# A change to a kernel

A Trainium2 kernel in raw Bass. Each change is traced through the code before it is run; then its result is given, and at the end why.

## The inputs

From the reference program:

~~~python
kernel_name = 'mk_metaformer_d1_conv_nchw1024_r4_504821'
~~~

The reference program's inputs, by name, type and shape:

~~~text
x: float32 [8, 256, 16, 16]
L0_conv_w1: float32 [8, 8]
L0_conv_b1: float32 [8]
L0_conv_gn_gamma: float32 [8]
L0_conv_gn_beta: float32 [8]
L0_conv_w_dw: float32 [8, 1, 3, 3]
L0_conv_b_dw: float32 [8]
L0_conv_w_pw: float32 [8, 8]
L0_conv_b_pw: float32 [8]
L0_conv_w_fp: float32 [8, 8]
L0_conv_b_fp: float32 [8]
L0_ffn_Wg: float32 [256, 8]
L0_ffn_W1: float32 [8, 256, 1024]
L0_ffn_b1: float32 [8, 1024]
L0_ffn_W2: float32 [8, 1024, 256]
L0_ffn_b2: float32 [8, 256]
~~~

## The kernel

This version passes the check below. Parts that the changes do not touch are left out, as marked.

~~~python
from contextlib import ExitStack
import numpy as np
import concourse.bass as bass
from concourse import mybir
ALU = mybir.AluOpType
ACT = mybir.ActivationFunctionType
AX_X = mybir.AxisListType.X
F32 = mybir.dt.float32
F16 = mybir.dt.float16
I32 = mybir.dt.int32
U32 = mybir.dt.uint32
P = 128
B, C, H, W = 8, 256, 16, 16
PX = H * W
NTOK = B * PX
NBLK = NTOK // P
CG = 8
HALVES = C // P
NT = B * HALVES
PAD = H + 2
KW = W // 2 + 1
NF = H * KW
NMIX = 2 * NF + H + W
TAPS = 3
E, F, TOP_K = 8, 1024, 2
DC, FC = C // P, F // P
SLOTS_MOST = NTOK * TOP_K
TILES = SLOTS_MOST // P + E - 1
TCOL = TILES + 1
TROWS = NTOK + P
EPS_C, EPS_G = 1e-6, 1e-5
XS, WS, HS, GS = 64.0, 256.0, 16.0, 16384.0
LOW = -3e38
PIECE = DC * F
EXPERT = 4 * PIECE
EARLY = 4
NSTG = 2
POOL_SPLITS = (0, 2, 4, 6, 8, 12)
DVE_SPLITS = tuple(n for n in range(2 * E) if n not in POOL_SPLITS)
UNROLL = 4
LEAD = 3
PEELED = 4
ROUNDS = (TILES - PEELED - 1) // UNROLL
TINY = 1e-30
def _columns(widths):
    at, out = 0, {}
    for name, n in widths:
        out[name] = slice(at, at + n)
        at += n
    return out, at
CONST, NCONST = _columns([("ident", P), ("blocks", P), ("resize", H), ("own", CG),
# ... lines 52 to 54 left out
PAR, NPAR = _columns([("w1", CG), ("wpw", CG), ("wdw", 9), ("b1", 1), ("gamma", 1), ("beta", 1),
                      ("bdw", 1), ("bpw", 1), ("bfp", 1), ("betarow", CG), ("wfp", CG * CG),
                      ("bpwrow", P), ("wg", HALVES * E), ("b1e", E * FC)])
def build(nc, x_tok, x_chan, const, const16, params, w1, w2, b2, out):
    with ExitStack() as ctx:
        def sb(name, shape, dt=F32):
            return ctx.enter_context(nc.sbuf_tensor(name, shape, dt))
        def sem(name):
            return ctx.enter_context(nc.semaphore(name))
        xn_rows = nc.dram_tensor("xn_rows", [TROWS, 2 * C], F16, kind="Internal").ap()
        wt = sb("wt", [P, E * EXPERT + NSTG * 2 * PIECE], F16)
        late = wt[:, EARLY * EXPERT:].bitcast(F32)
        stg = late[:, 2 * (E - EARLY) * PIECE:].rearrange("p (s n) -> p s n", n=PIECE)
        xln_tok = late[:, 0:NBLK * C].rearrange("p (k c) -> p k c", c=C)
        x_cm = late[:, 0:NT * PX].rearrange("p (t n) -> p t n", n=PX)
# ... lines 70 to 88 left out
        def view(at, n, dt=F32):
            v = fb[:, at:at + n]
            return v if dt is F32 else v.bitcast(dt)
# ... lines 92 to 113 left out
        eps_c, eps_g = eps[:, 0:1], eps[:, 1:2]
# ... lines 115 to 120 left out
        wgc = sb("wgc", [P, HALVES, E])
# ... lines 122 to 137 left out
        tmv = sb("tmv", [P, NBLK, 2])
        trs = sb("trs", [P, NBLK])
# ... lines 140 to 146 left out
        slot = sb("slot", [P, NBLK, E])
# ... lines 148 to 159 left out
        ps = ctx.enter_context(nc.psum_tensor("ps", [P, 8, 512], F32))
        QB, WB = [6, 7], [0, 1]
        xT_ps = ps[:, 0, 0:256].bitcast(F16)
        def h_ps(s):
            return ps[:, 1 + 2 * s:3 + 2 * s, :].rearrange("p b n -> p (b n)")
        def y_ps(s):
            return ps[:, 5 + s, :]
        const_in = sem("const_in")
        x_in = [sem(f"x_in{i}") for i in range(4)]
        stg_in = [sem(f"stg_in{i}") for i in range(NSTG)]
        raw_in = [sem(f"raw_in{i}") for i in range(2 * (E - EARLY))]
        b2_in = sem("b2_in")
        b2_step = sem("b2_step")
        xcm_in = sem("xcm_in")
        spare_set = sem("spare_set")
        t_out = sem("t_out")
        xn_out = [sem(f"xn_out{i}") for i in range(2)]
        hi_done = sem("hi_done")
        scaled_done = sem("scaled_done")
        pool_lo = sem("pool_lo")
        dve_lo = sem("dve_lo")
        dve_step = sem("dve_step")
        pad_zero = sem("pad_zero")
# ... lines 183 to 188 left out
        var_t = sem("var_t")
        dev_t = sem("dev_t")
# ... lines 191 to 196 left out
        fm_done = sem("fm_done")
# ... lines 198 to 212 left out
        z_done = sem("z_done")
        zt_done = sem("zt_done")
        t_done = sem("t_done")
        xn_done = sem("xn_done")
        xhi_done = sem("xhi_done")
        xlo_done = sem("xlo_done")
        logit_mm = sem("logit_mm")
# ... lines 220 to 226 left out
        b2_done = sem("b2_done")
# ... lines 228 to 242 left out
        def wpiece(n, part):
            at = (n // 2) * EXPERT
            if n % 2 == 0:
                return wt[:, at + part * PIECE:at + (part + 1) * PIECE]
            return wt[:, at + 2 * PIECE:at + EXPERT].rearrange("p (f v d) -> p f v d", f=FC, v=2)[:, :, part, :]
        def raw(n):
            k = n - 2 * EARLY
            return stg[:, n % NSTG, :] if k < 0 else late[:, (k + NSTG) * PIECE:(k + NSTG + 1) * PIECE]
        def wait_lo(engine, n):
            if n in POOL_SPLITS:
                engine.wait_ge(pool_lo, POOL_SPLITS.index(n) + 1)
            else:
                engine.wait_ge(dve_lo, DVE_SPLITS.index(n) + 1)
        def slot_of(u):
            return u if u < 4 else u % 2
        def staged(n):
            return raw(n) if n % 2 == 0 else raw(n).rearrange("p (f d) -> p f d", f=FC)
        w1_dram = w1.rearrange("e (c p) f -> e p c f", p=P)
        w2_dram = w2.rearrange("e (c p) d -> e p c d", p=P)
        out_rows = out[0:NTOK, :].rearrange("(k p) c -> p k c", p=P)
# ... lines 263 to 267 left out
        def moe(engine, step):
            for n in range(PEELED):
                step(0, n)
            with engine.Fori(0, ROUNDS) as j:
                for n in range(PEELED, PEELED + UNROLL):
                    step(j, n)
            for n in range(PEELED + UNROLL * ROUNDS, TILES):
                step(0, n)
        block = ctx.enter_context(nc.Block())
        @block.sync
        def _(sp):
            sp.dma_start(x_t := xt[:, 0:4, :], x_dram[:, 0:4, :]).then_inc(x_in[0], 16)
            sp.dma_start(par[:, :], params).then_inc(const_in, 16)
            sp.dma_start(cst[:, :], const).then_inc(const_in, 16)
            sp.dma_start(c16[:, :], const16).then_inc(const_in, 16)
            for q in range(1, 4):
                sp.dma_start(xt[:, 4 * q:4 * q + 4, :], x_dram[:, 4 * q:4 * q + 4, :]).then_inc(x_in[q], 16)
            for row in (0, 32):
                sp.dma_start(b2f[row:row + 1, :], b2).then_inc(b2_in, 16)
            sp.wait_ge(b2_zero, 2)
            sp.dma_start(xn_rows[NTOK:TROWS, :], zrow).then_inc(spare_set, 16)
            sp.dma_start(out[NTOK:TROWS, :], zrow.bitcast(F32)).then_inc(spare_set, 16)
            def load(n, arrived):
                src = (w1_dram if n % 2 == 0 else w2_dram)[n // 2]
                dst = raw(n).rearrange("p (c f) -> p c f", c=DC if n % 2 == 0 else FC)
                sp.dma_start(dst, src).then_inc(arrived, 16)
            def free(n):
                sp.wait_ge(hi_done, n + 1)
                wait_lo(sp, n)
            def load_after(n):
                free(n - NSTG)
                load(n, stg_in[n % NSTG])
            for n in range(NSTG):
                load(n, stg_in[n])
            load_after(2)
            sp.wait_ge(dft_done, NT)
            sp.wait_ge(tr_done, B)
            sp.dma_start(x_cm, x_chan.rearrange("b (a p) n -> p (b a) n", p=P)).then_inc(xcm_in, 16)
            load_after(3)
            load_after(4)
            def rows_out(b):
                sp.wait_ge(xhi_done, 2 * b + 2)
                sp.wait_ge(xlo_done, 2 * b + 2)
                sp.dma_start(xn_dram[:, 2 * b:2 * b + 2, :], xrow[:, b % 2]).then_inc(xn_out[b % 2], 16)
            for b in range(B):
                sp.wait_ge(t_done, b + 1)
                sp.dma_start(out_rows[:, 2 * b:2 * b + 2, :], xt[:, 2 * b:2 * b + 2, :]).then_inc(t_out, 16)
                if b < 3:
                    load_after(5 + b)
                elif b < 7:
                    rows_out(b - 3)
            sp.wait_ge(logit_mm, 1)
            for n in range(2 * EARLY, 2 * E):
                if n >= 2 * E - NSTG:
                    free(n - 2 * (E - EARLY))
                load(n, raw_in[n - 2 * EARLY])
            for b in range(4, B):
                rows_out(b)
        @block.gpsimd
        def _(pool):
            nc.gpsimd.memset(late[:, NBLK * C:NBLK * C + NT * PAD * PAD], 0.0).then_inc(pad_zero, 1)
            nc.gpsimd.memset(b2c[:, :], 0.0).then_inc(b2_zero, 1)
            nc.gpsimd.memset(zrow, 0.0).then_inc(b2_zero, 1)
            nc.gpsimd.memset(fb[:, 1824:2848], 0.0)
            nc.gpsimd.memset(fb[:, 0:1024], 0.0).then_inc(pad_zero, 1)
            g = nc.gpsimd
            pool.wait_ge(pad_zero, 2)
            pool.wait_ge(b2_step, 2)
            g.tensor_tensor(out=b2c[32:33, :], in0=b2f[32:33, :], in1=b2hi[32:33, :], op=ALU.subtract)\
                .then_inc(b2_done, 1)
            def split_lo(n):
                if n == 0:
                    pool.wait_ge(b2_done, 1)
                pool.wait_ge(scaled_done, POOL_SPLITS.index(n) + 1)
                g.tensor_tensor(out=wpiece(n, 1), in0=staged(n), in1=wpiece(n, 0), op=ALU.subtract)\
                    .then_inc(pool_lo, 1)
            def rows_lo(b):
                for k in (2 * b, 2 * b + 1):
                    pool.wait_ge(xhi_done, k + 1)
                    g.tensor_tensor(out=xrow[:, b % 2, k % 2, C:2 * C], in0=xn[:, k % 2, :],
                                    in1=xrow[:, b % 2, k % 2, 0:C], op=ALU.subtract).then_inc(xlo_done, 1)
            split_lo(0)
            for t in range(NT):
                pool.wait_ge(gate_sig, t // CG + 1)
                if t == 0:
                    pool.wait_ge(tr_copied, B)
                g.tensor_tensor(
                    out=gated[:, t].rearrange("p (h w) -> p h w", w=W), in0=xln_pad[:, t, 1:1 + H, 1:1 + W],
                    in1=sg[:, t, 0:H].unsqueeze(2).broadcast_to([P, H, W]), op=ALU.mult).then_inc(gate_row, 1)
            for u in range(NT // 2):
                if u == 0:
                    pool.wait_ge(fm_done, 1)
                if u >= 2:
                    pool.wait_ge(map_done, u - 1)
                for s in range(2):
                    t = 2 * u + s
                    g.tensor_tensor(
                        out=rf[:, u % 2, s * PX:(s + 1) * PX].rearrange("p (i j) -> p i j", j=W),
                        in0=cc("resize").unsqueeze(2).broadcast_to([P, H, W]),
                        in1=fm[:, t, :].unsqueeze(1).broadcast_to([P, H, W]), op=ALU.mult).then_inc(rf_done, 1)
                if u in (1, 3):
                    split_lo({1: 2, 3: 4}[u])
                if u >= 6:
                    rows_lo(u - 6)
            rows_lo(2)
            split_lo(6)
            for b in range(3, 6):
                rows_lo(b)
            split_lo(8)
            rows_lo(6)
            rows_lo(7)
            split_lo(12)
            pool.wait_ge(table_done, 1)
            pool.wait_ge(spare_set, 32)
            pool.wait_ge(t_out, 16 * B)
            for s in range(2):
                pool.wait_ge(xn_out[s], 16 * (B // 2))
            def gather(j, n):
                i, g = UNROLL * j + n, n % UNROLL
                if n >= UNROLL:
                    pool.wait_ge(xT_mm, i - (UNROLL - 1))
                copied, count = (gather_index, i - (UNROLL - 1)) if n >= UNROLL else (first_index, n + 1)
                nc.gpsimd.tensor_copy(idxc[:, g:g + 1], idx[:, bass.ds(i, 1)]).then_inc(copied, 1)
                pool.wait_ge(table_done, 1)
                pool.wait_ge(copied, count)
                nc.gpsimd.indirect_dma_start(
                    out=xg[:, g, :], out_offset=None, in_=xn_rows,
                    in_offset=bass.IndirectOffsetOnAxis(ap=idxc[:, g:g + 1].bitcast(U32), axis=0),
                ).then_inc(g_in[g], 16)
# ... lines 397 to 409 left out
            def step(j, n):
                if n >= LEAD:
                    add(j, n - LEAD)
                if not isinstance(j, int) or n + LEAD < TILES:
                    gather(j, n + LEAD)
# ... lines 415 to 417 left out
            for n in range(TILES - LEAD, TILES):
                add(0, n)
            pool.wait_ge(add_out, 16 * TILES)
        @block.scalar
        def _(act):
            pieces = [0]
            def split_hi():
                n = pieces[0]
                pieces[0] += 1
                if n < 2 * EARLY:
                    act.wait_ge(stg_in[n % NSTG], 16 * (n // NSTG + 1))
                else:
                    act.wait_ge(raw_in[n - 2 * EARLY], 16)
                k = n - 2 * EARLY
                if k >= NSTG:
                    wait_lo(act, n - NSTG)
                elif k >= 0:
                    act.wait_ge(logit_mm, 1)
                    act.wait_ge(zt_done, B)
                nc.scalar.activation(wpiece(n, 0), staged(n), ACT.Copy, scale=WS).then_inc(hi_done, 1)
                if n in POOL_SPLITS:
                    act.wait_ge(hi_done, n + 1)
                    nc.scalar.activation(raw(n), raw(n), ACT.Copy, scale=WS).then_inc(scaled_done, 1)
            def deviation(dst, var, eps, done):
                nc.scalar.activation(dst, var, ACT.Sqrt, bias=eps[:, 0:1]).then_inc(done, 1)
            act.wait_ge(eps_set, 1)
            for b in range(2):
# ... lines 445 to 449 left out
            for b in range(B):
# ... lines 451 to 462 left out
                if b == 1:
                    act.wait_ge(b2_in, 32)
                    act.wait_ge(b2_zero, 2)
                    nc.scalar.activation(b2c[0:1, :], b2f[0:1, :], ACT.Copy, scale=WS)
                    nc.scalar.activation(b2hi[32:33, :], b2f[32:33, :], ACT.Copy, scale=WS).then_inc(b2_step, 1)
                    act.wait_ge(b2_step, 1)
                    nc.scalar.activation(b2f[32:33, :], b2f[32:33, :], ACT.Copy, scale=WS).then_inc(b2_step, 1)
                if b in (3, 4):
                    split_hi()
            def shift(u):
                act.wait_ge(taps_mm, u + 1)
                if u >= 4:
                    act.wait_ge(map_done, u - 3 if u < 6 else u - 1)
                for r in range(TAPS):
                    q = slice(32 * r, 32 * r + 32)
                    src, dst, n = max(r - 1, 0), max(1 - r, 0), H - abs(r - 1)
                    a = nc.scalar.activation(
                        shifted[slot_of(u)][q, :].rearrange("p (t h w) -> p t h w", t=2, w=W)[:, :, dst:dst + n, :],
                        ps[q, QB[u % 2], :].rearrange("p (t h w) -> p t h w", t=2, w=W)[:, :, src:src + n, :],
                        ACT.Copy)
                a.then_inc(shift_done, 1)
            act.wait_ge(gate_mm, 1)
            for g in range(2):
                n = NT // 2
                nc.scalar.activation(sg[:, g * n:(g + 1) * n, :],
                                     ps[:, 4, g * 256:(g + 1) * 256].rearrange("p (t n) -> p t n", t=n),
                                     ACT.Sigmoid, bias=col("b1"), scale=1.0 / H).then_inc(gate_sig, 1)
            shift(0)
            act.wait_ge(exp_in, 2)
            nc.scalar.activation(s2r[:, 1, :], s2r[:, 0, :], ACT.Exp).then_inc(exp_done, 1)
            shift(1)
            act.wait_ge(mag_done, NT)
            nc.scalar.activation(mag, mag, ACT.Sqrt).then_inc(root_done, 1)
            shift(2)
            shift(3)
# ... lines 498 to 500 left out
            def sigmoids(u):
                act.wait_ge(map_done, u + 1)
                for t in (2 * u, 2 * u + 1):
                    if t == 0:
                        act.wait_ge(coef_done, 5)
                    if t >= 2:
                        act.wait_ge(z_done, t - 1)
                    nc.scalar.activation(sig[:, t % 2, :], ps[:, WB[u % 2], (t % 2) * PX:(t % 2 + 1) * PX],
                                         ACT.Sigmoid, bias=bias[:, t:t + 1]).then_inc(sig_done, 1)
            def rows_hi(b):
                for k in (2 * b, 2 * b + 1):
                    act.wait_ge(xn_done, k + 1)
                    if k % 2 == 0 and b >= 2:
                        act.wait_ge(xn_out[b % 2], 16 * (b // 2))
                    nc.scalar.activation(xrow[:, b % 2, k % 2, 0:C], xn[:, k % 2, :], ACT.Copy).then_inc(xhi_done, 1)
            def deviations(u):
                act.wait_ge(var_t, u - 1)
                for n in (u - 3, u - 2):
                    deviation(trs[:, 2 * n:2 * n + 2], tmv[:, 2 * n:2 * n + 2, 1], eps_g, dev_t)
            for u in range(B):
                sigmoids(u)
                if u in (0, 1, 4, 5):
                    shift(u + 4 if u < 2 else u + 2)
                if u in (3, 5, 7):
                    deviations(u)
                if u >= 4:
                    rows_hi(u - 4)
                if u in (1, 2, 3, 5, 6):
                    split_hi()
            deviations(B + 1)
            rows_hi(4)
            act.wait_ge(logit_done, 1)
            nc.scalar.activation(sgl[:, :, :], lg[:, :, :], ACT.Sigmoid).then_inc(sigl_done, 1)
            rows_hi(5)
            split_hi()
            split_hi()
            rows_hi(6)
            rows_hi(7)
            for _ in range(2 * (E - EARLY) - 2):
                split_hi()
            act.wait_ge(table_done, 1)
            def step(j, n):
                i, s = UNROLL * j + n, n % 2
                e = act.value_load(texp[0:1, bass.ds(i, 1)], min_val=0, max_val=E - 1)
                act.wait_ge(l1_mm, i + 1)
                if n >= 2:
                    act.wait_ge(h_done, i - 1)
                for f in range(FC):
                    a = nc.scalar.activation(hid[:, s, f * P:(f + 1) * P], h_ps(s)[:, f * P:(f + 1) * P],
                                             ACT.Gelu_apprx_tanh,
                                             bias=par[:, bass.ds(e * FC + (PAR["b1e"].start + f), 1)],
                                             scale=1.0 / (XS * WS))
                a.then_inc(gelu_done, 1)
            moe(act, step)
        @block.tensor
        def _(pe):
# ... lines 557 to 587 left out
            def taps(u):
                if u >= 2:
                    pe.wait_ge(shift_done, u - 1)
                for k in range(TAPS):
                    m = pe.matmul(ps[0:96, QB[u % 2], :], tapw[:, k, :],
                                  xln_pad[:, 2 * u:2 * u + 2, 1:1 + H, k:k + W],
                                  start=(k == 0), stop=(k == TAPS - 1))
                m.then_inc(taps_mm, 1)
# ... lines 596 to 618 left out
            pe.wait_ge(gate_sig, 2)
            for k in range(NBLK):
                for a in range(HALVES):
                    pe.matmul(ps[:, 4, k * E:(k + 1) * E], x_cm[:, k // 2 * 2 + a, k % 2 * P:(k % 2 + 1) * P],
                              wgc[:, a, :], start=(k == 0 and a == 0), stop=False, skip_group_check=True)
            taps(4)
            pe.wait_ge(small_ready, 5)
            pe.matmul(ps[:, 5, 288:288 + NT], cc("blocks"), bterm[:, :], start=True, stop=True).then_inc(small_mm, 1)
            taps(5)
            def back(b):
# ... lines 629 to 675 left out
            def turn(j, n):
                g = n % UNROLL
                pe.wait_ge(g_in[g], 16 * (j + n // UNROLL) + 16)
                for c in range(4):
                    m = pe.transpose(xT_ps[:, c * P:(c + 1) * P], xg[:, g, c * P:(c + 1) * P], ident16)
                m.then_inc(xT_mm, 1)
            expert = [pe.alloc_register(f"expert{n}") for n in range(UNROLL)]
            def load_expert(j, n):
                pe.reg_load(expert[n % UNROLL], texp[0:1, bass.ds(UNROLL * j + n, 1)])
            def step(j, n):
                i, s = UNROLL * j + n, n % 2
                one, two = n < TILES, n >= 2
                if one:
                    e1 = pe.snap(expert[n % UNROLL], min_val=0, max_val=E - 1)
                if two:
                    e2 = pe.snap(expert[(n - 2) % UNROLL], min_val=0, max_val=E - 1)
                if n < 2:
                    pe.wait_ge(xT_done, i + 1)
                else:
                    pe.wait_ge(h_done, i - 1)
                for f in range(FC):
                    for c in range(DC if one else 0):
                        dst = h_ps(s)[:, f * P:(f + 1) * P]
                        hi = wt[:, bass.ds(e1 * EXPERT + (c * F + f * P), P)]
                        lo = wt[:, bass.ds(e1 * EXPERT + (PIECE + c * F + f * P), P)]
                        pe.matmul(dst, hi, xT[:, s, c * P:(c + 1) * P], start=(c == 0 and f % 4 == 0), stop=False,
                                  skip_group_check=True)
                        pe.matmul(dst, hi, xT[:, s, (2 + c) * P:(3 + c) * P], start=False, stop=False,
                                  skip_group_check=True)
                        m = pe.matmul(dst, lo, xT[:, s, c * P:(c + 1) * P], start=False, stop=(c == DC - 1),
                                      skip_group_check=True)
                        if (f, c) == (FC - 1, DC - 1):
                            m.then_inc(l1_mm, 1)
                    if two:
                        w = wt[:, bass.ds(e2 * EXPERT + (2 * PIECE + f * 2 * C), 2 * C)]
                        hi = wt[:, bass.ds(e2 * EXPERT + (2 * PIECE + f * 2 * C), C)]
                        pe.matmul(y_ps(s), hhi[:, s, f * P:(f + 1) * P], w, start=(f == 0), stop=False)
                        pe.matmul(y_ps(s)[:, 0:C], hlo[:, s, f * P:(f + 1) * P], hi, start=False, stop=False)
                    if f == 1 and (not isinstance(j, int) or n + 1 < TILES):
                        turn(j, n + 1)
                    if f == FC // 2 and (not isinstance(j, int) or n + 1 < TILES):
                        load_expert(j, n + 1)
                if two:
                    pe.matmul(y_ps(s)[:, 0:C], c16[:, C16["bias"]], b2c[:, bass.ds(e2 * C, C)],
                              start=False, stop=True).then_inc(l2_mm, 1)
# ... lines 721 to 726 left out
        def _(dve):
            v = nc.vector
            steps = [0]
            def link(ins):
                steps[0] += 1
                ins.then_inc(dve_step, 1)
                dve.wait_ge(dve_step, steps[0])
            def split_lo(n):
                dve.wait_ge(hi_done, n + 1)
                v.scalar_tensor_tensor(out=wpiece(n, 1), in0=staged(n), scalar=WS, in1=wpiece(n, 0),
                                       op0=ALU.mult, op1=ALU.subtract).then_inc(dve_lo, 1)
            def diag(dst, row):
                return v.tensor_tensor(out=dst.rearrange("p (g c) -> p g c", c=CG),
                                       in0=cc("blocks").rearrange("p (g c) -> p g c", c=CG),
                                       in1=row.unsqueeze(1).broadcast_to([P, P // CG, CG]), op=ALU.mult)
# ... lines 742 to 745 left out
            def stats_c(b):
                if b % 2 == 0:
                    dve.wait_ge(x_in[b // 2], 16)
                for k in (2 * b, 2 * b + 1):
                    ins = v.bn_stats(bn6[:, k, :], xt[:, k, :])
                link(ins)
                for k in (2 * b, 2 * b + 1):
                    ins = v.bn_aggr(mv[:, k, :], bn6[:, k, :])
                ins.then_inc(var_c, 1)
            def norm_c(b):
                dve.wait_ge(dev_c, b + 1)
                link(v.reciprocal(rstd[:, 2 * b:2 * b + 2], rstd[:, 2 * b:2 * b + 2]))
                for k in (2 * b, 2 * b + 1):
                    ins = v.tensor_scalar(xln_tok[:, k, :], xt[:, k, :], mv[:, k, 0:1], rstd[:, k:k + 1],
                                          ALU.subtract, ALU.mult)
                ins.then_inc(ln_done, 1)
            def power(t):
                dve.wait_ge(sq_done, t + 1)
                if t == 0:
                    dve.wait_ge(spare_set, 32)
                v.scalar_tensor_tensor(out=mag[:, t, :], in0=sq[:, t % 2, 0:NF], scalar=TINY, in1=sq[:, t % 2, NF:2 * NF],
                                       op0=ALU.max, op1=ALU.add).then_inc(mag_done, 1)
# ... lines 768 to 809 left out
                norm_c(b)
                power(2 * (b - 2))
                power(2 * (b - 2) + 1)
            for b in (B - 2, B - 1):
                power(2 * b)
                power(2 * b + 1)
            dve.wait_ge(tr_copied, B)
            link(v.tensor_reduce(out=tot[:, :], in_=rc[:, :, 0:H], axis=AX_X, op=ALU.add))
            v.tensor_copy(r3[:, :, 1:2], tot[:, :].unsqueeze(2))
            v.tensor_tensor(out=r3[:, :, 0:1], in0=tot[:, :].unsqueeze(2), in1=rc[:, :, H - 1:H], op=ALU.subtract)
# ... lines 820 to 834 left out
            def gate(t):
                dve.wait_ge(gate_row, t + 1)
                gv = gated[:, t].rearrange("p (h w) -> p h w", w=W)
                v.tensor_tensor(out=gv, in0=gv, in1=sg[:, t, H:H + W].unsqueeze(1).broadcast_to([P, H, W]),
                                op=ALU.mult).then_inc(gated_done, 1)
# ... lines 840 to 873 left out
            def weigh(t):
                if t >= 4:
                    dve.wait_ge(map_done, t // 2 - 1)
                v.tensor_scalar(coefw[:, t % 4, :], cc("blocks"), coef[:, t:t + 1], None, ALU.mult).then_inc(coef_done, 1)
            dve.wait_ge(dve_step, steps[0])
            for t in range(4):
                weigh(t)
            dve.wait_ge(small_mm, 4)
            v.tensor_scalar(bias[:, :], ps[:, 5, 288:288 + NT], col("bfp"), None, ALU.add).then_inc(coef_done, 1)
            split_lo(1)
            def apply_gate(t):
                dve.wait_ge(sig_done, t + 1)
                v.tensor_tensor(out=z[:, t, :].rearrange("p (h w) -> p h w", w=W), in0=inner(t, 1)[:, 0],
                                in1=sig[:, t % 2, :].rearrange("p (h w) -> p h w", w=W), op=ALU.mult).then_inc(z_done, 1)
            def add_x(b):
                dve.wait_ge(zt_done, b + 1)
                v.tensor_tensor(out=xt[:, 2 * b:2 * b + 2, :], in0=ps[:, 2 + b % 2, :].rearrange("p (k c) -> p k c", c=C),
                                in1=xt[:, 2 * b:2 * b + 2, :], op=ALU.add).then_inc(t_done, 1)
            def stats_t(b):
                dve.wait_ge(t_done, b + 1)
                for k in (2 * b, 2 * b + 1):
                    ins = v.bn_stats(bn6[:, k, :], xt[:, k, :])
                link(ins)
                for k in (2 * b, 2 * b + 1):
                    ins = v.bn_aggr(tmv[:, k, :], bn6[:, k, :])
                ins.then_inc(var_t, 1)
            def invert(b, n):
                dve.wait_ge(dev_t, b + n)
                at = slice(2 * b, 2 * (b + n))
                link(v.reciprocal(trs[:, at], trs[:, at]))
                link(v.tensor_scalar(trs64[:, at], trs[:, at], XS, None, ALU.mult))
            def norm_t(b):
                for k in (2 * b, 2 * b + 1):
                    if k >= 2:
                        dve.wait_ge(xlo_done, k - 1)
                        dve.wait_ge(xhi_done, k - 1)
                    v.tensor_scalar(xn[:, k % 2, :], xt[:, k, :], tmv[:, k, 0:1], trs64[:, k:k + 1],
                                    ALU.subtract, ALU.mult).then_inc(xn_done, 1)
            for b in range(B + 2):
# ... lines 913 to 918 left out
                if b >= 2:
                    add_x(b - 2)
                    stats_t(b - 2)
                if 4 <= b < B:
                    invert(b - 4, 1)
                    norm_t(b - 4)
                if b in (2, 4, 7):
                    split_lo({2: 3, 4: 5, 7: 7}[b])
            invert(4, 2)
            norm_t(4)
            invert(6, 2)
            dve.wait_ge(logit_mm, 1)
            link(v.tensor_tensor(out=lg[:, :, :], in0=ps[:, 4, 0:NBLK * E].rearrange("p (k e) -> p k e", e=E),
                                 in1=trs[:, :].unsqueeze(2).broadcast_to([P, NBLK, E]), op=ALU.mult))
# ... lines 933 to 944 left out
                                           op0=ALU.mult, op1=ALU.add).then_inc(logit_done, 1)
                    dve.wait_ge(logit_done, 1)
            v.tensor_tensor(out=sel16[:, :, :], in0=pick[:, 0], in1=pick[:, 1], op=ALU.add).then_inc(sel_done, 1)
            norm_t(5)
            dve.wait_ge(prefix_mm, 1)
            link(v.tensor_copy(cnt[:, :], ps[:, 5, NBLK * E:(NBLK + 1) * E]))
            over = view(2176, E * NBLK).rearrange("p (e k) -> p e k", k=NBLK)
# ... lines 952 to 955 left out
            link(v.tensor_tensor(out=low, in0=cc("before").rearrange("p (e j) -> p e j", j=E),
                                 in1=tcnt[:, 0, :].unsqueeze(1).broadcast_to([P, E, E]), op=ALU.mult))
# ... lines 958 to 976 left out
            link(v.tensor_scalar(place16[:, 2], psum_pick[:, :, 1, :], GS, None, ALU.mult))
            link(v.scalar_tensor_tensor(out=place16[:, 3], in0=psum_pick[:, :, 1, :], scalar=GS, in1=place16[:, 2],
                                        op0=ALU.mult, op1=ALU.subtract))
            dve.wait_ge(t_out, 16 * B)
            flat = lambda n: place16[:, n].rearrange("p a k -> p (a k)")
            by_tile = lambda x: x.unsqueeze(2).broadcast_to([P, 2 * NBLK, TCOL])
            v.tensor_tensor(out=hot, in0=c16[:, C16["iota"]].unsqueeze(1).broadcast_to([P, 2 * NBLK, P]),
                            in1=flat(0).unsqueeze(2).broadcast_to([P, 2 * NBLK, P]), op=ALU.is_equal)
# ... lines 985 to 988 left out
                ins = v.tensor_tensor(out=pay[:, half, 1, :], in0=pay[:, half, 0, :],
                                      in1=tok16[:, :].unsqueeze(2).broadcast_to([P, NBLK, TCOL]), op=ALU.mult)
            ins.then_inc(hot_done, 1)
            norm_t(6)
            link(v.tensor_tensor(out=texpf[:, :, :], in0=cc("tiles").unsqueeze(2).broadcast_to([P, TCOL, E]),
                                 in1=tcnt[:, 2, :].unsqueeze(1).broadcast_to([P, TCOL, E]), op=ALU.is_ge))
            link(v.tensor_reduce(out=texpc[:, :], in_=texpf[:, :, :], axis=AX_X, op=ALU.add))
            v.tensor_scalar(texp[:, :], texpc[:, :], float(E - 1), None, ALU.min)
            norm_t(7)
            dve.wait_ge(table_mm, 1)
            link(v.tensor_scalar(found[:, :], ps[:, 7, TCOL:2 * TCOL], cc("spare"), None, ALU.add))
            v.scalar_tensor_tensor(out=idx[:, :], in0=ps[:, 7, 0:TCOL], scalar=cc("minusrow"), in1=found[:, :],
                                   op0=ALU.mult, op1=ALU.add).then_inc(table_done, 1)
            for n in (2, 3):
                ins = v.tensor_tensor(out=pay[:, :, n, :], in0=pay[:, :, 0, :], in1=by_tile(flat(n)), op=ALU.mult)
            ins.then_inc(hot_done, 1)
            for n in DVE_SPLITS[EARLY:]:
                split_lo(n)
            dve.wait_ge(table_mm, 2)
            unscale = 1.0 / (GS * WS * HS)
            link(v.tensor_scalar(gates[:, :], ps[:, 6, 0:TCOL], unscale, None, ALU.mult))
            link(v.scalar_tensor_tensor(out=gates[:, :], in0=ps[:, 6, TCOL:2 * TCOL], scalar=unscale, in1=gates[:, :],
                                        op0=ALU.mult, op1=ALU.add))
            def rows_T(j, n):
                i, s = UNROLL * j + n, n % 2
                dve.wait_ge(xT_mm, i + 1)
                if n >= 2:
                    dve.wait_ge(l1_mm, i - 1)
                v.tensor_copy(xT[:, s, :], xT_ps).then_inc(xT_done, 1)
            def halves(j, n):
                i, s = UNROLL * j + n, n % 2
                dve.wait_ge(gelu_done, i + 1)
                if n >= 2:
                    dve.wait_ge(l2_mm, i - 1)
                v.tensor_scalar(hhi[:, s, :], hid[:, s, :], HS, None, ALU.mult).then_inc(hhi_done, 1)
                dve.wait_ge(hhi_done, i + 1)
                v.scalar_tensor_tensor(out=hlo[:, s, :], in0=hid[:, s, :], scalar=HS, in1=hhi[:, s, :],
                                       op0=ALU.mult, op1=ALU.subtract).then_inc(h_done, 1)
            def scaled(j, n):
                i, s = UNROLL * j + n, n % 2
                gate = gates[:, bass.ds(i, 1)]
                dve.wait_ge(l2_mm, i + 1)
                if n >= 2:
                    dve.wait_ge(add_out, 16 * i - 16)
                v.tensor_scalar(yb[:, s, :], y_ps(s)[:, C:2 * C], gate, None, ALU.mult).then_inc(ylo_done, 1)
                dve.wait_ge(ylo_done, i + 1)
                v.scalar_tensor_tensor(out=yb[:, s, :], in0=y_ps(s)[:, 0:C], scalar=gate, in1=yb[:, s, :],
                                       op0=ALU.mult, op1=ALU.add).then_inc(y_done, 1)
            def step(j, n):
                if not isinstance(j, int) or n + 1 < TILES:
                    rows_T(j, n + 1)
                if n >= 1:
                    halves(j, n - 1)
                if n >= 2:
                    scaled(j, n - 2)
# ... lines 1044 to 1086 left out
def kernel(**inputs):
# ... lines 1088 to 1094 left out
    par[:, PAR["w1"]] = np.tile(g["w1"].T, (n, 1))
    par[:, PAR["wpw"]] = np.tile(g["w_pw"].T, (n, 1))
    par[:, PAR["wdw"]] = np.tile(g["w_dw"].reshape(CG, 9), (n, 1))
    for name, key in (("b1", "b1"), ("gamma", "gn_gamma"), ("beta", "gn_beta"), ("bdw", "b_dw"), ("bpw", "b_pw"), ("bfp", "b_fp")):
        par[:, PAR[name]] = np.tile(g[key][:, None], (n, 1))
    par[:, PAR["betarow"]] = g["gn_beta"][None, :]
    par[:, PAR["wfp"]] = g["w_fp"].reshape(1, -1)
    par[:, PAR["bpwrow"]] = np.tile(g["b_pw"], n)[None, :]
# ... lines 1103 to 1114 left out
    aps = [nc.dram_tensor(k, v.shape, mybir.dt.from_np(v.dtype), kind="ExternalInput").ap() for k, v in arrays.items()]
    out = nc.dram_tensor("out", (TROWS, C), F32, kind="ExternalOutput").ap()
# ... lines 1117 to 1121 left out
~~~

## The check

Each version is built for the chip and then run in the instruction-level simulator with its race detector on. The run must end, and the outputs must be finite and agree with the reference within bounds. A version can fail by a data race, a semaphore race, a deadlock, NaN or inf, wrong values, a read of memory that it has not written, or a refusal by the build. The simulator fills memory that was never written with NaN and refuses most reads of bytes that still belong to an earlier tile.

## Change 1, to the kernel above

~~~diff
--- before.py
+++ after.py
@@ -35,8 +35,9 @@
 EXPERT = 4 * PIECE
 EARLY = 4
 NSTG = 2
-POOL_SPLITS = (0, 2, 4, 6, 8, 12)
-DVE_SPLITS = tuple(n for n in range(2 * E) if n not in POOL_SPLITS)
+ORDER = (1, 0, 3, 2, 5, 7, 4, 6, 8, 9, 15, 10, 11, 12, 13, 14)
+POOL_SPLITS = (0, 2, 4, 8, 10, 12)
+DVE_SPLITS = tuple(n for n in ORDER if n not in POOL_SPLITS)
 UNROLL = 4
 LEAD = 3
 PEELED = 4
@@ -167,7 +168,6 @@
         const_in = sem("const_in")
         x_in = [sem(f"x_in{i}") for i in range(4)]
         stg_in = [sem(f"stg_in{i}") for i in range(NSTG)]
-        raw_in = [sem(f"raw_in{i}") for i in range(2 * (E - EARLY))]
         b2_in = sem("b2_in")
         b2_step = sem("b2_step")
         xcm_in = sem("xcm_in")
@@ -176,6 +176,7 @@
         xn_out = [sem(f"xn_out{i}") for i in range(2)]
         hi_done = sem("hi_done")
         scaled_done = sem("scaled_done")
+        x_logit_mm = sem("x_logit_mm")
         pool_lo = sem("pool_lo")
         dve_lo = sem("dve_lo")
         dve_step = sem("dve_step")
@@ -245,18 +246,17 @@
             if n % 2 == 0:
                 return wt[:, at + part * PIECE:at + (part + 1) * PIECE]
             return wt[:, at + 2 * PIECE:at + EXPERT].rearrange("p (f v d) -> p f v d", f=FC, v=2)[:, :, part, :]
-        def raw(n):
-            k = n - 2 * EARLY
-            return stg[:, n % NSTG, :] if k < 0 else late[:, (k + NSTG) * PIECE:(k + NSTG + 1) * PIECE]
+        def splits(n):
+            return (POOL_SPLITS, 0) if n in POOL_SPLITS else (DVE_SPLITS, 1)
+        def wait_hi(engine, n):
+            engine.wait_ge(hi_done, ORDER.index(n) + 1)
         def wait_lo(engine, n):
-            if n in POOL_SPLITS:
-                engine.wait_ge(pool_lo, POOL_SPLITS.index(n) + 1)
-            else:
-                engine.wait_ge(dve_lo, DVE_SPLITS.index(n) + 1)
+            engine.wait_ge(pool_lo if n in POOL_SPLITS else dve_lo, splits(n)[0].index(n) + 1)
         def slot_of(u):
             return u if u < 4 else u % 2
         def staged(n):
-            return raw(n) if n % 2 == 0 else raw(n).rearrange("p (f d) -> p f d", f=FC)
+            piece = stg[:, splits(n)[1], :]
+            return piece if n % 2 == 0 else piece.rearrange("p (f d) -> p f d", f=FC)
         w1_dram = w1.rearrange("e (c p) f -> e p c f", p=P)
         w2_dram = w2.rearrange("e (c p) d -> e p c d", p=P)
         out_rows = out[0:NTOK, :].rearrange("(k p) c -> p k c", p=P)
@@ -287,24 +287,20 @@
             sp.wait_ge(b2_zero, 2)
             sp.dma_start(xn_rows[NTOK:TROWS, :], zrow).then_inc(spare_set, 16)
             sp.dma_start(out[NTOK:TROWS, :], zrow.bitcast(F32)).then_inc(spare_set, 16)
-            def load(n, arrived):
+            def load(n):
+                shared, slot = splits(n)
+                if n != shared[0]:
+                    wait_lo(sp, shared[shared.index(n) - 1])
                 src = (w1_dram if n % 2 == 0 else w2_dram)[n // 2]
-                dst = raw(n).rearrange("p (c f) -> p c f", c=DC if n % 2 == 0 else FC)
-                sp.dma_start(dst, src).then_inc(arrived, 16)
-            def free(n):
-                sp.wait_ge(hi_done, n + 1)
-                wait_lo(sp, n)
-            def load_after(n):
-                free(n - NSTG)
-                load(n, stg_in[n % NSTG])
-            for n in range(NSTG):
-                load(n, stg_in[n])
-            load_after(2)
+                dst = stg[:, slot, :].rearrange("p (c f) -> p c f", c=DC if n % 2 == 0 else FC)
+                sp.dma_start(dst, src).then_inc(stg_in[slot], 16)
+            for n in ORDER[0:6]:
+                load(n)
             sp.wait_ge(dft_done, NT)
             sp.wait_ge(tr_done, B)
             sp.dma_start(x_cm, x_chan.rearrange("b (a p) n -> p (b a) n", p=P)).then_inc(xcm_in, 16)
-            load_after(3)
-            load_after(4)
+            for n in ORDER[6:10]:
+                load(n)
             def rows_out(b):
                 sp.wait_ge(xhi_done, 2 * b + 2)
                 sp.wait_ge(xlo_done, 2 * b + 2)
@@ -312,17 +308,12 @@
             for b in range(B):
                 sp.wait_ge(t_done, b + 1)
                 sp.dma_start(out_rows[:, 2 * b:2 * b + 2, :], xt[:, 2 * b:2 * b + 2, :]).then_inc(t_out, 16)
-                if b < 3:
-                    load_after(5 + b)
-                elif b < 7:
-                    rows_out(b - 3)
-            sp.wait_ge(logit_mm, 1)
-            for n in range(2 * EARLY, 2 * E):
-                if n >= 2 * E - NSTG:
-                    free(n - 2 * (E - EARLY))
-                load(n, raw_in[n - 2 * EARLY])
-            for b in range(4, B):
+                if b in (1, 2, 3):
+                    load({1: 15, 2: 10, 3: 11}[b])
+            for b in range(B):
                 rows_out(b)
+                if b in (0, 1, 3):
+                    load({0: 12, 1: 13, 3: 14}[b])
         @block.gpsimd
         def _(pool):
             nc.gpsimd.memset(late[:, NBLK * C:NBLK * C + NT * PAD * PAD], 0.0).then_inc(pad_zero, 1)
@@ -335,9 +326,10 @@
             pool.wait_ge(b2_step, 2)
             g.tensor_tensor(out=b2c[32:33, :], in0=b2f[32:33, :], in1=b2hi[32:33, :], op=ALU.subtract)\
                 .then_inc(b2_done, 1)
+            def scale(n):
+                wait_hi(pool, n)
+                g.tensor_scalar(staged(n), staged(n), WS, None, ALU.mult).then_inc(scaled_done, 1)
             def split_lo(n):
-                if n == 0:
-                    pool.wait_ge(b2_done, 1)
                 pool.wait_ge(scaled_done, POOL_SPLITS.index(n) + 1)
                 g.tensor_tensor(out=wpiece(n, 1), in0=staged(n), in1=wpiece(n, 0), op=ALU.subtract)\
                     .then_inc(pool_lo, 1)
@@ -346,7 +338,10 @@
                     pool.wait_ge(xhi_done, k + 1)
                     g.tensor_tensor(out=xrow[:, b % 2, k % 2, C:2 * C], in0=xn[:, k % 2, :],
                                     in1=xrow[:, b % 2, k % 2, 0:C], op=ALU.subtract).then_inc(xlo_done, 1)
-            split_lo(0)
+            pool.wait_ge(b2_done, 1)
+            for n in (0, 2):
+                scale(n)
+                split_lo(n)
             for t in range(NT):
                 pool.wait_ge(gate_sig, t // CG + 1)
                 if t == 0:
@@ -354,6 +349,8 @@
                 g.tensor_tensor(
                     out=gated[:, t].rearrange("p (h w) -> p h w", w=W), in0=xln_pad[:, t, 1:1 + H, 1:1 + W],
                     in1=sg[:, t, 0:H].unsqueeze(2).broadcast_to([P, H, W]), op=ALU.mult).then_inc(gate_row, 1)
+            scale(4)
+            split_lo(4)
             for u in range(NT // 2):
                 if u == 0:
                     pool.wait_ge(fm_done, 1)
@@ -365,18 +362,19 @@
                         out=rf[:, u % 2, s * PX:(s + 1) * PX].rearrange("p (i j) -> p i j", j=W),
                         in0=cc("resize").unsqueeze(2).broadcast_to([P, H, W]),
                         in1=fm[:, t, :].unsqueeze(1).broadcast_to([P, H, W]), op=ALU.mult).then_inc(rf_done, 1)
-                if u in (1, 3):
-                    split_lo({1: 2, 3: 4}[u])
-                if u >= 6:
-                    rows_lo(u - 6)
-            rows_lo(2)
-            split_lo(6)
-            for b in range(3, 6):
+                if u == 3:
+                    scale(8)
+                if u == 4:
+                    split_lo(8)
+            scale(10)
+            split_lo(10)
+            for b in range(3):
                 rows_lo(b)
-            split_lo(8)
-            rows_lo(6)
-            rows_lo(7)
+            scale(12)
+            rows_lo(3)
             split_lo(12)
+            for b in range(4, B):
+                rows_lo(b)
             pool.wait_ge(table_done, 1)
             pool.wait_ge(spare_set, 32)
             pool.wait_ge(t_out, 16 * B)
@@ -422,22 +420,19 @@
         def _(act):
             pieces = [0]
             def split_hi():
-                n = pieces[0]
+                n = ORDER[pieces[0]]
                 pieces[0] += 1
-                if n < 2 * EARLY:
-                    act.wait_ge(stg_in[n % NSTG], 16 * (n // NSTG + 1))
-                else:
-                    act.wait_ge(raw_in[n - 2 * EARLY], 16)
-                k = n - 2 * EARLY
-                if k >= NSTG:
-                    wait_lo(act, n - NSTG)
-                elif k >= 0:
+                shared, slot = splits(n)
+                act.wait_ge(stg_in[slot], 16 * (shared.index(n) + 1))
+                if n in (8, 9):
+                    act.wait_ge(x_logit_mm, 1)
+                elif n == 15:
+                    act.wait_ge(fm_done, 1)
+                elif n in (10, 11, 12):
+                    act.wait_ge(z_done, {10: 7, 11: 13, 12: 16}[n])
+                elif n in (13, 14):
                     act.wait_ge(logit_mm, 1)
-                    act.wait_ge(zt_done, B)
                 nc.scalar.activation(wpiece(n, 0), staged(n), ACT.Copy, scale=WS).then_inc(hi_done, 1)
-                if n in POOL_SPLITS:
-                    act.wait_ge(hi_done, n + 1)
-                    nc.scalar.activation(raw(n), raw(n), ACT.Copy, scale=WS).then_inc(scaled_done, 1)
             def deviation(dst, var, eps, done):
                 nc.scalar.activation(dst, var, ACT.Sqrt, bias=eps[:, 0:1]).then_inc(done, 1)
             act.wait_ge(eps_set, 1)
@@ -467,7 +462,7 @@
                     nc.scalar.activation(b2hi[32:33, :], b2f[32:33, :], ACT.Copy, scale=WS).then_inc(b2_step, 1)
                     act.wait_ge(b2_step, 1)
                     nc.scalar.activation(b2f[32:33, :], b2f[32:33, :], ACT.Copy, scale=WS).then_inc(b2_step, 1)
-                if b in (3, 4):
+                if b in (1, 2, 3, 5, 6):
                     split_hi()
             def shift(u):
                 act.wait_ge(taps_mm, u + 1)
@@ -491,6 +486,7 @@
             act.wait_ge(exp_in, 2)
             nc.scalar.activation(s2r[:, 1, :], s2r[:, 0, :], ACT.Exp).then_inc(exp_done, 1)
             shift(1)
+            split_hi()
             act.wait_ge(mag_done, NT)
             nc.scalar.activation(mag, mag, ACT.Sqrt).then_inc(root_done, 1)
             shift(2)
@@ -513,31 +509,29 @@
                     if k % 2 == 0 and b >= 2:
                         act.wait_ge(xn_out[b % 2], 16 * (b // 2))
                     nc.scalar.activation(xrow[:, b % 2, k % 2, 0:C], xn[:, k % 2, :], ACT.Copy).then_inc(xhi_done, 1)
-            def deviations(u):
-                act.wait_ge(var_t, u - 1)
-                for n in (u - 3, u - 2):
-                    deviation(trs[:, 2 * n:2 * n + 2], tmv[:, 2 * n:2 * n + 2, 1], eps_g, dev_t)
+            def deviations(b):
+                act.wait_ge(var_t, b + 4)
+                deviation(trs[:, 2 * b:2 * b + 8], tmv[:, 2 * b:2 * b + 8, 1], eps_g, dev_t)
             for u in range(B):
                 sigmoids(u)
                 if u in (0, 1, 4, 5):
                     shift(u + 4 if u < 2 else u + 2)
-                if u in (3, 5, 7):
-                    deviations(u)
-                if u >= 4:
-                    rows_hi(u - 4)
-                if u in (1, 2, 3, 5, 6):
+                if u in (0, 1, 2, 4, 6):
                     split_hi()
-            deviations(B + 1)
-            rows_hi(4)
+            deviations(0)
+            rows_hi(0)
+            deviations(4)
+            rows_hi(1)
             act.wait_ge(logit_done, 1)
             nc.scalar.activation(sgl[:, :, :], lg[:, :, :], ACT.Sigmoid).then_inc(sigl_done, 1)
-            rows_hi(5)
             split_hi()
+            rows_hi(2)
             split_hi()
-            rows_hi(6)
-            rows_hi(7)
-            for _ in range(2 * (E - EARLY) - 2):
-                split_hi()
+            rows_hi(3)
+            split_hi()
+            for b in range(4, B):
+                rows_hi(b)
+            split_hi()
             act.wait_ge(table_done, 1)
             def step(j, n):
                 i, s = UNROLL * j + n, n % 2
@@ -619,8 +613,9 @@
             pe.wait_ge(gate_sig, 2)
             for k in range(NBLK):
                 for a in range(HALVES):
-                    pe.matmul(ps[:, 4, k * E:(k + 1) * E], x_cm[:, k // 2 * 2 + a, k % 2 * P:(k % 2 + 1) * P],
-                              wgc[:, a, :], start=(k == 0 and a == 0), stop=False, skip_group_check=True)
+                    m = pe.matmul(ps[:, 4, k * E:(k + 1) * E], x_cm[:, k // 2 * 2 + a, k % 2 * P:(k % 2 + 1) * P],
+                                  wgc[:, a, :], start=(k == 0 and a == 0), stop=False, skip_group_check=True)
+            m.then_inc(x_logit_mm, 1)
             taps(4)
             pe.wait_ge(small_ready, 5)
             pe.matmul(ps[:, 5, 288:288 + NT], cc("blocks"), bterm[:, :], start=True, stop=True).then_inc(small_mm, 1)
@@ -732,7 +727,7 @@
                 ins.then_inc(dve_step, 1)
                 dve.wait_ge(dve_step, steps[0])
             def split_lo(n):
-                dve.wait_ge(hi_done, n + 1)
+                wait_hi(dve, n)
                 v.scalar_tensor_tensor(out=wpiece(n, 1), in0=staged(n), scalar=WS, in1=wpiece(n, 0),
                                        op0=ALU.mult, op1=ALU.subtract).then_inc(dve_lo, 1)
             def diag(dst, row):
@@ -810,9 +805,13 @@
                 norm_c(b)
                 power(2 * (b - 2))
                 power(2 * (b - 2) + 1)
+                if b in (3, 6):
+                    split_lo({3: 1, 6: 3}[b])
             for b in (B - 2, B - 1):
                 power(2 * b)
                 power(2 * b + 1)
+                if b == B - 2:
+                    split_lo(5)
             dve.wait_ge(tr_copied, B)
             link(v.tensor_reduce(out=tot[:, :], in_=rc[:, :, 0:H], axis=AX_X, op=ALU.add))
             v.tensor_copy(r3[:, :, 1:2], tot[:, :].unsqueeze(2))
@@ -880,7 +879,7 @@
                 weigh(t)
             dve.wait_ge(small_mm, 4)
             v.tensor_scalar(bias[:, :], ps[:, 5, 288:288 + NT], col("bfp"), None, ALU.add).then_inc(coef_done, 1)
-            split_lo(1)
+            split_lo(7)
             def apply_gate(t):
                 dve.wait_ge(sig_done, t + 1)
                 v.tensor_tensor(out=z[:, t, :].rearrange("p (h w) -> p h w", w=W), in0=inner(t, 1)[:, 0],
@@ -897,9 +896,9 @@
                 for k in (2 * b, 2 * b + 1):
                     ins = v.bn_aggr(tmv[:, k, :], bn6[:, k, :])
                 ins.then_inc(var_t, 1)
-            def invert(b, n):
-                dve.wait_ge(dev_t, b + n)
-                at = slice(2 * b, 2 * (b + n))
+            def invert(b):
+                dve.wait_ge(dev_t, b // 4 + 1)
+                at = slice(2 * b, 2 * b + 8)
                 link(v.reciprocal(trs[:, at], trs[:, at]))
                 link(v.tensor_scalar(trs64[:, at], trs[:, at], XS, None, ALU.mult))
             def norm_t(b):
@@ -919,14 +918,13 @@
                 if b >= 2:
                     add_x(b - 2)
                     stats_t(b - 2)
-                if 4 <= b < B:
-                    invert(b - 4, 1)
-                    norm_t(b - 4)
-                if b in (2, 4, 7):
-                    split_lo({2: 3, 4: 5, 7: 7}[b])
-            invert(4, 2)
-            norm_t(4)
-            invert(6, 2)
+                if b in (0, 3, 5):
+                    split_lo({0: 6, 3: 9, 5: 15}[b])
+                if b == B:
+                    invert(0)
+                    norm_t(0)
+            norm_t(1)
+            invert(4)
             dve.wait_ge(logit_mm, 1)
             link(v.tensor_tensor(out=lg[:, :, :], in0=ps[:, 4, 0:NBLK * E].rearrange("p (k e) -> p k e", e=E),
                                  in1=trs[:, :].unsqueeze(2).broadcast_to([P, NBLK, E]), op=ALU.mult))
@@ -945,7 +943,7 @@
                                            op0=ALU.mult, op1=ALU.add).then_inc(logit_done, 1)
                     dve.wait_ge(logit_done, 1)
             v.tensor_tensor(out=sel16[:, :, :], in0=pick[:, 0], in1=pick[:, 1], op=ALU.add).then_inc(sel_done, 1)
-            norm_t(5)
+            norm_t(2)
             dve.wait_ge(prefix_mm, 1)
             link(v.tensor_copy(cnt[:, :], ps[:, 5, NBLK * E:(NBLK + 1) * E]))
             over = view(2176, E * NBLK).rearrange("p (e k) -> p e k", k=NBLK)
@@ -977,7 +975,9 @@
             link(v.tensor_scalar(place16[:, 2], psum_pick[:, :, 1, :], GS, None, ALU.mult))
             link(v.scalar_tensor_tensor(out=place16[:, 3], in0=psum_pick[:, :, 1, :], scalar=GS, in1=place16[:, 2],
                                         op0=ALU.mult, op1=ALU.subtract))
+            norm_t(3)
             dve.wait_ge(t_out, 16 * B)
+            dve.wait_ge(xn_done, 8)
             flat = lambda n: place16[:, n].rearrange("p a k -> p (a k)")
             by_tile = lambda x: x.unsqueeze(2).broadcast_to([P, 2 * NBLK, TCOL])
             v.tensor_tensor(out=hot, in0=c16[:, C16["iota"]].unsqueeze(1).broadcast_to([P, 2 * NBLK, P]),
@@ -989,20 +989,23 @@
                 ins = v.tensor_tensor(out=pay[:, half, 1, :], in0=pay[:, half, 0, :],
                                       in1=tok16[:, :].unsqueeze(2).broadcast_to([P, NBLK, TCOL]), op=ALU.mult)
             ins.then_inc(hot_done, 1)
-            norm_t(6)
+            split_lo(11)
+            norm_t(4)
             link(v.tensor_tensor(out=texpf[:, :, :], in0=cc("tiles").unsqueeze(2).broadcast_to([P, TCOL, E]),
                                  in1=tcnt[:, 2, :].unsqueeze(1).broadcast_to([P, TCOL, E]), op=ALU.is_ge))
             link(v.tensor_reduce(out=texpc[:, :], in_=texpf[:, :, :], axis=AX_X, op=ALU.add))
             v.tensor_scalar(texp[:, :], texpc[:, :], float(E - 1), None, ALU.min)
-            norm_t(7)
+            norm_t(5)
             dve.wait_ge(table_mm, 1)
             link(v.tensor_scalar(found[:, :], ps[:, 7, TCOL:2 * TCOL], cc("spare"), None, ALU.add))
             v.scalar_tensor_tensor(out=idx[:, :], in0=ps[:, 7, 0:TCOL], scalar=cc("minusrow"), in1=found[:, :],
                                    op0=ALU.mult, op1=ALU.add).then_inc(table_done, 1)
+            norm_t(6)
+            norm_t(7)
             for n in (2, 3):
                 ins = v.tensor_tensor(out=pay[:, :, n, :], in0=pay[:, :, 0, :], in1=by_tile(flat(n)), op=ALU.mult)
             ins.then_inc(hot_done, 1)
-            for n in DVE_SPLITS[EARLY:]:
+            for n in (13, 14):
                 split_lo(n)
             dve.wait_ge(table_mm, 2)
             unscale = 1.0 / (GS * WS * HS)
~~~

### Trace

1. Hunks in order.
 - Constants: `ORDER` is added. `POOL_SPLITS` becomes 0,2,4,8,10,12 and `DVE_SPLITS` becomes 1,3,5,7,6,9,15,11,13,14.
 - Semaphores: `raw_in` goes, `x_logit_mm` arrives.
 - Helpers: `raw` goes; `staged(n)` uses `stg` slot 0 for Pool pieces and slot 1 for DVE pieces; `wait_hi` counts in `ORDER`.
 - Sync: `load` waits for the previous lo of its slot; loads move among `t_out` and `rows_out`.
 - Pool: `scale` replaces the ACT scaling on `scaled_done`; `rows_lo` moves.
 - ACT: new waits in `split_hi`, new call places; `deviations` covers 8 columns; `rows_hi` moves.
 - PE: the last matmul that reads `x_cm` increments `x_logit_mm`.
 - DVE: moved `split_lo`, `invert`, `norm_t`; new `xn_done` wait.

2. Does the per-slot `stg_in` let a wait be met by the wrong load? `load(n)` runs `wait_lo(sp, shared[shared.index(n) - 1])` first, and every lo follows its hi, which follows the earlier `stg_in`. One load per slot is in flight, so 16*(index+1) identifies it. The Trainium skill's DMA page asks for one semaphore per in-flight slot, which this is.

3. Is the Pool rescale ordered? `wait_hi(pool, n)` precedes the in-place `tensor_scalar` on `stg[:,0]`; `split_lo` waits `scaled_done` at index+1; the next load waits `pool_lo`. Pool call order 0,2,4,8,10,12 equals `POOL_SPLITS`. Operands are SBUF, and 256 is a power of two. Closed by those waits.

4. Count of `split_hi`: 5 in the `b` loop, 1 after `shift(1)`, 5 in the `u` loop, 4 in the tail: 15 of 16. The old code prints 2+5+2+6 = 15 too, so one call lies in omitted lines on either version. If it stands after `shift(3)`, the `u` loop takes 6, 8, 9, 15, 10 and the tail 11, 12, 13, 14.

5. Does a hi write hit live data in `late`? Expert 4 is fp32 words 0..4095, the words of `x_cm`; pieces 8 and 9 wait `x_logit_mm`, raised by the last matmul reading it. The memset suggests padded tiles at 4096 + 324t. Piece 10 covers 4096..6143, tiles 0..6, wait `z_done` 7. Piece 11 covers 6144..8191, through tile 12, wait 13. Piece 12 starts at 8192 and waits 16. Piece 15 waits `fm_done`; what lies at 14336..16383 is not printed.

6. `deviations(0)` waits `var_t` 4 and `deviations(4)` waits 8; `invert(0)` waits `dev_t` 1 and `invert(4)` waits 2. Slices are 0:8 and 8:16. The counts agree.

7. Does `hot` overwrite `xt` rows that moved `norm_t` calls still read? `hot` is 32*128 fp16, 2048 fp32 words, eight rows of 256. The new `xn_done` 8 covers rows 0..7. Its address and that of `pay` are omitted, so nothing more can be said.

8. Early blocking on Sync: loads 1,0,3,2,5,7. Load 3 needs lo(1), at DVE b = 3; load 5 needs lo(3), at b = 6; load 7 needs lo(5), in the tail loop. ACT takes 1,0,3,2,5 at b = 1,2,3,5,6. Each hi comes before the DVE call that needs it, and no printed line closes a loop. Middle: load 15 needs lo(9) at DVE b = 3, after `add_x(1)` raised `t_done` 2; load 11 needs lo(15) at b = 5, after `add_x(3)` raised `t_done` 4. Those proceed.

9. Late part on Sync: after `rows_out(0)`, load 12 needs lo(10), which Pool does before any `rows_lo`. After `rows_out(1)`, load 13 needs lo(11). DVE does `split_lo(11)` after `norm_t(3)`; that needs xhi and xlo up to 6, given by `rows_hi(2)` and `rows_lo(2)`. `rows_hi(2)` needs `xn_out[0]` 16, from `rows_out(0)`, already issued. So lo(11) arrives.

10. After `rows_out(3)`, Sync runs `load({0: 12, 1: 13, 3: 14}[b])` with n = 14. The previous piece in `DVE_SPLITS` is 13, index 8, so Sync waits `dve_lo` >= 9. DVE calls before that point are 1,3,5,7,6,9,15,11: eight. The ninth is `for n in (13, 14): split_lo(n)`, which now stands after `norm_t(6)`, `norm_t(7)` and the last `pay` products.

11. Can `norm_t(7)` run while Sync stands there? For k = 14 it waits `xlo_done` 13 and `xhi_done` 13. The thirteenth `xhi_done` comes from `rows_hi(6)`, k = 12. There `k % 2 == 0 and b >= 2` gives `act.wait_ge(xn_out[b % 2], 16 * (b // 2))`, that is `xn_out[0]` >= 48. `xn_out[0]` is raised by `rows_out(0)`, `rows_out(2)` and `rows_out(4)`. Only the first two precede load 14 in the Sync stream, so it stands at 32.

12. Is there a way around? `rows_hi(4)` needs 32 on slot 0 and passes; `rows_hi(5)` needs `xn_out[1]` 32, from `rows_out(1)` and `rows_out(3)`, and passes. So `xhi_done` reaches 12, and `norm_t(6)`, needing 11 and 12, passes. Then the ring closes: Sync waits for lo(13); DVE is in `norm_t(7)` ahead of it; that waits for ACT's `rows_hi(6)`; that waits for `rows_out(4)`, behind load 14 on Sync. Each queue issues its waits in program order, and no other printed line increments `dve_lo`, `xhi_done` or `xn_out`. In the old code all loads were issued before `rows_out(4)`, and their waits named early pieces, so the ring did not exist.

13. Weighing: an overlap at `hot`, `pay` or piece 15 is possible only through unseen addresses. The ring of steps 10 to 12 depends on no timing and no unseen value. The forecast is that the kernel stops with Sync, DVE and ACT waiting on one another, Pool and PE behind them.

Verdict before the run: it deadlocks (chance of passing: 4 in 100).

### Result

The version deadlocked.

~~~text
DeadlockException: Deadlock detected!
simulate(): machine quiescent with 46 timeline(s) still parked — deadlock:
  core 0 I-124: parked on SemWait { wait: SyncWait { sync_type: semaphore, id: 118, ant_name: Some("dve_lo"), wait_mode: sem_ge_imm, wait_value: Some(9), wait_reg: None }, receive_overhead_ns: 0 }
  core 0 I-1938: parked on SemWait { wait: SyncWait { sync_type: semaphore, id: 162, ant_name: Some("hot_done"), wait_mode: sem_ge_imm, wait_value: Some(2), wait_reg: None }, receive_overhead_ns: 29 }
~~~

## Trying a fix

Steps 10 to 12 found this fault: the parked wait of I-124 on `dve_lo` at 9 is Sync's wait for lo(13) in load 14, ahead of `rows_out(4)`. The repair has to issue `rows_out(4)` first. Moving one load leaves the DVE order alone.

~~~diff
--- before.py
+++ after.py
@@ -313,6 +313,6 @@
             for b in range(B):
                 rows_out(b)
-                if b in (0, 1, 3):
-                    load({0: 12, 1: 13, 3: 14}[b])
+                if b in (0, 1, 4):
+                    load({0: 12, 1: 13, 4: 14}[b])
         @block.gpsimd
         def _(pool):
~~~

With `rows_out(4)` ahead of load 14, `xn_out[0]` reaches 48, `rows_hi(6)` brings `xhi_done` to 14, and `norm_t(7)` passes before lo(13). `rows_hi(7)` needs `rows_out(5)`, which follows load 14, but lo(13) does not need `rows_hi(7)`. All counts stay the same. The remaining risk is an overlap behind the old ring, at `hot`, `pay` or piece 15, whose addresses are not printed; the waits beside them make that the less likely outcome. Chance of passing: 85 in 100.

The patched version passed the check.

The run confirms that the moved load cures the deadlock; it was not run on a chip. The load gives up its place ahead of `rows_out(4)`. "I-124" as "Sync's wait" is a likely reading, since the message names no engine. "The repair has to issue `rows_out(4)` first" is too strong: `split_lo(13)` ahead of `norm_t(7)` is another place, which needs hi 13 early enough.

## Why change 1 failed

The deciding rule comes from the code: each engine meets its waits in program order, so a wait must not need anything queued behind it. Before the change, the order of Sync kept every load ahead of `rows_out(4)`, and of the pieces the loads waited on early ones only. A chip would hang too, since these are the kernel's own semaphore waits; the Trainium skill's page on debugging hangs names unsatisfiable semaphore waits as a cause.

The trace in hindsight. The forecast was right, and steps 10 to 12 decided it; they hold.

Step 4 rested on a guess: 15 `split_hi` calls are printed and the sixteenth was placed after `shift(3)`. The ring does not depend on where hi 13 falls. Steps 5 and 7 left piece 15 and the addresses of `hot` and `pay` open through omitted lines. The patched version leaves them as they were and passed, so the check finds no fault there; this settles nothing about a chip.

To carry over. When an instruction with a wait is moved on its queue, list what the awaited increment stands behind on its own engine, follow those waits through the other engines, and check that none of them needs anything queued after the moved wait. Here that is a store queued after the load.
